# A change to a kernel

A Trainium2 kernel in raw Bass. Each change is traced through the code before it is run; then its result is given, and at the end why.

## The inputs

From the reference program:

~~~python
kernel_name = 'mk_adaln_d2_jaxref_r4_a226e6'
~~~

The reference program's inputs, by name, type and shape:

~~~text
L0_attn_x: float32 [8, 1024, 256]
L0_attn_W_query: float32 [256, 256]
L0_attn_W_key: float32 [256, 256]
L0_attn_W_value: float32 [256, 256]
L0_attn_W_proj: float32 [256, 256]
L0_attn_b_proj: float32 [256]
L0_ffn_W_r: float32 [256, 256]
L0_ffn_W_k: float32 [256, 256]
L0_ffn_W_v: float32 [256, 256]
L0_ffn_mu_r: float32 [256]
L0_ffn_mu_k: float32 [256]
L0_c: float32 [8, 256]
L0_wmod: float32 [256, 1536]
L1_attn_Wq: float32 [256, 256]
L1_attn_Wk: float32 [256, 256]
L1_attn_Wv: float32 [256, 256]
L1_attn_Wo: float32 [256, 256]
L1_ffn_W: float32 [256, 256]
L1_ffn_b: float32 [256]
L1_ffn_lora_down: float32 [4, 100]
L1_ffn_lora_up: float32 [50, 4]
L1_ffn_down_aux: float32 [100, 256]
L1_ffn_up_aux: float32 [256, 50]
L1_c: float32 [8, 256]
L1_wmod: float32 [256, 1536]
~~~

## The kernel

This version passes the check below. Parts that the changes do not touch are left out, as marked.

~~~python
import numpy as np
import concourse.bass as bass
from concourse import mybir
from contextlib import ExitStack
B, T, D = 8, 1024, 256
H, DH = 16, 16
P = 128
NT = T // P
FC = D // P
GH = 4
NG = H // GH
HPT = P // DH
BANK = 512
RING = 4
SMALL = 3
HELD = 4
BLOCKS = T // BANK
HH = H // 2
LAYERS = 2
# ... lines 20 to 33 stand in the diff
    return [(kt, max(0, kt * P - blk * BANK)) for kt in range((blk + 1) * BANK // P)]
def is_diagonal(blk, kt):
    return kt >= blk * (BANK // P)
# ... lines 37 to 44 stand in the diff
    after = {}
# ... lines 46 to 54 stand in the diff
                after.setdefault(n + LAG, []).append(("context", g, blk, kt, q0))
                if kt == (blk + 1) * BANK // P - 1:
                    after.setdefault(n + LAG + 1, []).append(("save", g, blk))
                    for part in range(4 if g % 2 else 3):
                        after.setdefault(n + LAG + 2 + part, []).append(("norm", g, blk, part))
        for item in after.get(n, []):
            items.append((at, item))
# ... lines 62 to 68 stand in the diff
def piece_width(qt, blk):
    return BANK if qt // 4 > blk else (qt % 4 + 1) * P
# ... lines 71 to 77 stand in the diff
        steps += own
# ... lines 79 to 85 stand in the diff
    return sum(80 + piece_width(qt, blk) for qt, blk, _ in step[3])
def max_items(slot):
    steps = [(slot, s) for s in MAX_STEPS[LEAD:]] + [((slot + 1) % 4, s) for s in MAX_STEPS[:LEAD]]
    n = len(MAX_STEPS) - LEAD
    steps[n - 2:n + 4] = [steps[n], steps[n - 2], *steps[n + 1:n + 4], steps[n - 1]]
    total = sum(step_cost(s) for _, s in steps)
    items, at = [], 0.0
    for unit, s in steps:
# ... lines 94 to 96 left out
def spread(start, end, items):
    return [(start + (end - start) * n / len(items), i) for n, i in enumerate(items)]
# ... lines 99 to 102 left out
    items = [(n + lag, kind, n) for kind, lag in zip(kinds, lags) for n in range(4)]
    return spread(start, end, [(kind, n) for _, kind, n in sorted(items, key=lambda x: x[0])])
LN_STEPS = 33
def post_items(unit, at):
    layer = UNITS[unit][1]
    proj = [("proj", unit, n) for n in range(4)]
    norm = [("ln", unit, 1, n) for n in range(LN_STEPS)]
    turned = [("turned", unit, 1, fc, tb) for fc in range(FC) for tb in range(2)]
    items = [(0.002, ("scale", unit, 0))]
# ... lines 112 to 124 left out
    else:
        items += spread(*at["bias2"], [("bias", unit, n) for n in range(4)])
        items += y_items(unit, *at["y1"])
        step = (at["y1"][1] - at["y1"][0]) / 4
# ... lines 129 to 133 left out
def pre_items(unit, at):
    layer = UNITS[unit][1]
    items = [(at["v1"] + 0.01, ("pre_loads", unit))]
    items += spread(*at["ln1"], [("ln", unit, 0, n) for n in range(LN_STEPS)])
    items += spread(*at["turn1"], [("turned", unit, 0, fc, tb) for fc in range(FC) for tb in range(2)])
    kinds, lags = (("qk", "rope", "sum", "hi", "split"), QK_LAGS) if layer else (("qk", "hi", "split"), QK_LAGS[:3])
# ... lines 140 to 146 stand in the diff
         "proj": (0.0850, 0.1350),
         "ln2": (0.1435, 0.1800),
         "turn2": (0.1992, 0.2242),
# ... lines 150 to 187 left out
def merge(others, steps):
    out, steps, pe, dve, ends = [], list(steps), 0.0, 0.0, [0.0] * SMALL
    for p, i in others:
        while steps and (steps[0][0] <= p - WINDOW or (steps[0][0] <= p + WINDOW and dve <= pe + SLACK)):
            if steps[0][1][0] == "rows" and out and out[-1][0] == "half" and i == out[-1][2]:
                break
            if steps[0][1][0] == "rows" and any(o[0] == "half" and o[2] == i for o in out[-4:]):
# ... lines 195 to 208 stand in the diff
            dve += (600, 100, 300, 600)[i[3]]
        elif i[0] == "half":
# ... lines 211 to 217 left out
    return out + [step for _, step in steps]
def step_columns(step):
    return sum(piece_width(qt, blk) for qt, blk, _ in step[4])
WINDOW, SLACK = 0.0070, 10.0
HALVED = ("proj", "gate", "y", "key", "qk", "value")
# ... lines 223 to 229 stand in the diff
    for p, i in others:
        if i[0] in HALVED:
            split.append((p, ("half", i[1], i)))
        split.append((p, i))
    out = merge(split, give_way(max_items(slot), dense, dve_cost, 110000.0, WAY[1]))
# ... lines 235 to 238 left out
FIRST_ITEMS = [i for _, i in sorted([x for x in pre_items(0, LIGHT)], key=lambda x: x[0])] + \
    [(s[0], 0, *s[1:]) for s in MAX_STEPS[:LEAD]]
FIRST_ITEMS = [("x_load", 0, n) for n in range(4)] + FIRST_ITEMS[:1] + [("spill", 0), ("post_loads", 3)] + FIRST_ITEMS[1:]
assert FIRST_ITEMS[4] == ("pre_loads", 0)
LOOP_ITEMS = [(slot, i) for slot in range(4) for i in slot_items(slot)]
LAST_ITEMS = [i for _, i in sorted(post_items(3, LIGHT), key=lambda x: x[0]) if i[0] not in ("post_loads", "x_load")]
TURN_KINDS = ("score", "rows", "proj", "turned", "gate", "key", "y", "qk", "rope", "value")
def events(item):
# ... lines 247 to 253 stand in the diff
        e[f"stack_{item[2]}"] = 1
    if kind == "ln" and item[3] == LN_STEPS - 1:
# ... lines 256 to 271 left out
FIRST = totals(FIRST_ITEMS)
EACH = totals([i for _, i in LOOP_ITEMS])
# ... lines 274 to 278 left out
class Place:
    def __init__(self, section, it=None):
        self.section, self.it, self.counts, self.turns = section, it, {}, {}
    def base(self, kind, first=None, each=None):
        first = FIRST.get(kind, 0) if first is None else first
        each = EACH.get(kind, 0) if each is None else each
        return {"first": lambda: 0, "loop": lambda: self.it * each + first,
                "last": lambda: PAIRS * each + first}[self.section]()
    def own(self, kind):
        return self.counts.get(kind, 0)
    def now(self, kind, more=0, unit=1):
        if self.section == "loop":
            return self.it * (EACH.get(kind, 0) * unit) + (FIRST.get(kind, 0) + self.own(kind) + more) * unit
        return (self.base(kind) + self.own(kind) + more) * unit
    def turn(self):
        return self.own("turn")
    def slot(self, turn=None):
        turn = self.turn() if turn is None else turn
        return (turn if self.section == "first" else FIRST["turn"] + turn) % RING
    def uses(self, turn):
        if self.section == "first":
# ... lines 300 to 314 stand in the diff
        if self.section != "loop":
            return B - 1 if post else 0
# ... lines 317 to 322 left out
def adaln_program(nc, x, c0, c1, wmod0, wmod1, wqkv, wout, bias, wffn, mu, lora, wbase, rope, rows_c, out):
    f32, f16, bf16, i32 = mybir.dt.float32, mybir.dt.float16, mybir.dt.bfloat16, mybir.dt.int32
    ALU = mybir.AluOpType
    ACT = mybir.ActivationFunctionType
    AX = mybir.AxisListType.X
# ... lines 328 to 334 stand in the diff
    with ctx:
        def sb(name, shape, dt=f32):
            return ctx.enter_context(nc.sbuf_tensor(name, shape, dt))
        def sem(name):
            return ctx.enter_context(nc.semaphore(name))
# ... lines 340 to 347 stand in the diff
        ctx_b = sb("ctx_b", [P, BANK])
        ctx_n = sb("ctx_n", [P, BLOCKS, BANK])
        ctxT = sb("ctxT", [P, NG // 2, T])
        region = sb("region", [P, 8 * T])
        mask = sb("mask", [P, BANK], bf16)
        mx = sb("mx", [P, 2, GH * NT, 2])
        mxc = sb("mxc", [P, 2, GH * NT])
        m_hi = sb("m_hi", [GH * NT, 2, P], f16)
        m_lo = sb("m_lo", [GH * NT, 2, P], f16)
# ... lines 357 to 373 left out
        parts = region[:, 2 * T:4 * T].bitcast(f16).rearrange("p (w s t) -> p w s t", w=2, s=2)
# ... lines 375 to 399 left out
        big = ctx.enter_context(nc.psum_tensor("big", [P, RING, BANK], f32))
        ctx_ps = ctx.enter_context(nc.psum_tensor("ctx_ps", [P, BANK], f32))
        small = ctx.enter_context(nc.psum_tensor("small", [P, SMALL, BANK], f32))
        consts_in = sem("consts_in")
        consts_set = sem("consts_set")
        stacks_clear = sem("stacks_clear")
# ... lines 406 to 409 left out
        rows_in = sem("rows_in")
# ... lines 411 to 414 left out
        filled = sem("filled")
        freed = [sem(f"freed_{i}") for i in range(RING)]
        s_filled = sem("s_filled")
        s_freed = sem("s_freed")
# ... lines 419 to 421 left out
        sum_done = sem("sum_done")
        diff_ready = sem("diff_ready")
# ... lines 424 to 430 stand in the diff
        masked = sem("masked")
        pv_done = sem("pv_done")
# ... lines 433 to 442 left out
        v_chain = sem("v_chain")
        g_chain = sem("g_chain")
# ... lines 445 to 454 stand in the diff
            for turn in {at.slot(t): t for t in sorted(turns)}.values():
                wait_emptied(eng, at, turn)
        def sections(eng, step):
            at = Place("first")
# ... lines 459 to 473 left out
        def _(sp):
# ... lines 475 to 486 left out
            def step(at, slot, item):
                kind, unit = item[0], item[1]
                stream, layer = UNITS[unit] if unit < 4 else (0, 0)
                if kind == "spill":
                    sp.wait_ge(pro_v, 7)
                    sp.dma_start(gate_dram.rearrange("b l n -> b (l n)"), gate_raw).then_inc(gates_out, 16)
                    sp.dma_start(weff_dram, w_lin.rearrange("p c n -> p (c n)")).then_inc(gates_out, 16)
# ... lines 494 to 503 stand in the diff
                        sp.wait_ge(y_added, at.now("y_add"))
                        settle(sp)
                    b = at.it * 2 + stream if at.section == "loop" else B - 1
                    src = wout[layer].rearrange("(g p) n -> p g n", p=P)
# ... lines 508 to 510 left out
                    else:
                        sp.dma_start(w_lin, weff_dram.rearrange("p (c n) -> p c n", c=FC)).then_inc(post_loaded, 16)
# ... lines 513 to 516 left out
                    sp.dma_start(bias_bc[:], bias[layer:layer + 1, :].broadcast_to([P, D])).then_inc(post_loaded, 16)
                elif kind == "pre_loads":
                    if at.section != "first":
                        sp.wait_ge(filled, at.now("turn"))
                    sp.dma_start(w_qkv[:], wqkv[layer].rearrange("w (c p) n -> p w c n", p=P)).then_inc(pre_loaded, 16)
                elif kind == "ln" and item[2] == 0 and item[3] == 0 and layer == 1:
                    sp.wait_ge(y_added, at.now("y_add"))
                    sp.dma_start(cos_sb, cos).then_inc(tables_loaded, 16)
                    sp.dma_start(sin_sb, sin).then_inc(tables_loaded, 16)
                elif kind == "parts_save":
# ... lines 527 to 556 stand in the diff
                    b = at.batch(unit, slot, True)
                    n = item[2]
# ... lines 559 to 568 left out
                    sp.dma_start(x_res[:, stream, 2 * n:2 * n + 2],
                                 src.rearrange("(t p) n -> p t n", p=P)[:, 2 * n:2 * n + 2])\
                        .then_inc(x_loaded[stream], 16)
            sections(sp, step)
            sp.wait_ge(stored, 16 * 4 * (PAIRS * 2 + 1))
            sp.wait_ge(x_loaded[0], 16 * 4 * (PAIRS + 1))
        @block.gpsimd
        def _(pool):
            g = nc.gpsimd
            g.memset(ident[:], 0.0).then_inc(g_chain, 1)
            g.memset(mask[:], 0.0).then_inc(g_chain, 1)
            g.memset(v_ones[:], 1.0).then_inc(consts_set, 1)
# ... lines 581 to 583 left out
            g.affine_select(out=ident[:], in_=ident[:], compare_op=ALU.not_equal, fill=1.0, base=0,
                            pattern=[[-1, P]], channel_multiplier=1).then_inc(consts_set, 1)
            g.affine_select(out=mask[:, BANK - P:], in_=mask[:, BANK - P:], compare_op=ALU.is_ge, fill=NEG, base=0,
# ... lines 587 to 593 stand in the diff
                kind, unit = item[0], item[1]
                if kind == "mask":
                    _, g_, blk, kt, q0 = item
                    wait_emptied(pool, at, at.turns["score", g_, blk, kt])
                    settle(pool)
                    diag = probs[:, context_number(slot, g_, blk, kt) % HELD, :, q0:q0 + P]
                    g.affine_select(out=diag, in_=diag, compare_op=ALU.is_ge, fill=0.0, base=0,
                                    pattern=[[0, GH], [1, P]], channel_multiplier=-1).then_inc(masked, 1)
                elif kind == "scale" and item[2] == 0:
                    layer = UNITS[unit][1]
# ... lines 604 to 606 left out
                    g.tensor_tensor(bias_bc[:], bias_bc[:], gates[:, layer], ALU.mult).then_inc(bias_gated, 1)
# ... lines 608 to 610 left out
                elif kind == "bias":
                    stream, layer = UNITS[unit]
# ... lines 613 to 616 left out
                    own = x_res[:, stream, 2 * n:2 * n + 2]
                    g.tensor_tensor(own, own, bias_bc[:].rearrange("p (o n) -> p o n", o=1).broadcast_to([P, 2, D]),
                                    ALU.add).then_inc(biased, 1)
                elif kind == "mix" and item[4] == 0:
                    _, _, fc, tb, _ = item
                    if (fc, tb) == (0, 0):
                        wait_all_emptied(pool, at, [at.turns["turned", unit, 1, c, k] for c in range(FC) for k in range(2)])
# ... lines 624 to 626 left out
                elif kind == "square":
                    _, _, ft, tb = item
                    wait_emptied(pool, at, at.turns["key", unit, ft, tb])
                    own = k_act[:, ft, tb * BANK:(tb + 1) * BANK]
                    g.tensor_tensor(own, own, own, ALU.mult).then_inc(squared, 1)
                elif kind == "sum":
                    _, _, ft, w, tb = item
                    own, n = qk32[:, w, tb * BANK:(tb + 1) * BANK], at.own("sum")
                    wait_emptied(pool, at, at.turns["rope", unit, ft, w, tb])
                    pool.wait_ge(rope_cos_ready, at.now("sum", 1))
                    g.tensor_tensor(own, rope_cos[:, n % 2], rope_sin[:, n % 2], ALU.add).then_inc(sum_done, 1)
                elif kind == "split":
                    _, _, ft, w, tb = item
                    own = qk32[:, w, tb * BANK:(tb + 1) * BANK]
                    pool.wait_ge(hi_ready, at.now("split", 1))
                    hi, lo = (parts[:, w, s, tb * BANK:(tb + 1) * BANK] for s in range(2))
                    g.tensor_tensor(lo, own, hi, ALU.subtract).then_inc(split_done, 1)
                elif kind == "rope":
                    _, _, ft, w, tb = item
# ... lines 646 to 648 left out
                    wait_emptied(pool, at, at.turns["qk", unit, ft, w, tb])
# ... lines 650 to 657 left out
        def _(act):
            s = nc.scalar
            act.wait_ge(consts_in, 16 * n_consts)
            s.activation(silu_e, silu_in, ACT.Exp, scale=-1.0).then_inc(silu_exp, 1)
# ... lines 662 to 679 stand in the diff
                    act.wait_ge(pv_done, at.loops(4 * CONTEXTS) + context_number(slot, g, blk, (blk + 1) * 4 - 1) + 1 + HELD)
                    act.wait_ge(u_read, at.loops(4 * NG * BLOCKS) + n + 1)
                    s.activation(ctx_u[:], ctx_ps[:], ACT.Copy).then_inc(ctx_saved, 1)
                elif kind == "turned":
                    _, _, which, fc, tb = item
                    act.wait_ge(modc_ready, at.now("normed"))
                    wait_filled(act, at)
                    col = which * 2 + fc
                    s.activation(hT[:, fc, 1 + tb * BANK:1 + (tb + 1) * BANK], bank, ACT.Identity,
                                 scale=modc[:, which, col + 4:col + 5], bias=modc[:, which, col:col + 1])\
                        .then_inc(emptied, 1)
                elif kind == "qk":
                    _, _, ft, w, tb = item
# ... lines 693 to 695 left out
                    s.activation(qk32[:, w, tb * BANK:(tb + 1) * BANK], bank, ACT.Copy, scale=SCALE if w == 0 else 1.0)\
                        .then_inc(emptied, 1)
                elif kind == "hi":
                    _, _, ft, w, tb = item
                    if layer:
                        act.wait_ge(sum_done, at.now("sum"))
# ... lines 702 to 708 stand in the diff
                    t = item[3] - (LN_STEPS - NT)
                    if t == 0:
                        act.wait_ge(factors_ready, at.now("normed", 1))
                    ins = s.activation(xn[:, t, :], x_res[:, UNITS[unit][0], t, :], ACT.Identity,
                                       scale=rstd[:, t:t + 1], bias=nmr[:, t:t + 1])
                    if t == NT - 1:
                        ins.then_inc(xn_ready, 1)
                elif kind == "value":
                    _, _, half, n = item
                    wait_filled(act, at)
                    s.activation(v_ones[:, n * 4:(n + 1) * 4, half * HH:(half + 1) * HH, 0:DH],
                                 bank.rearrange("p (t h d) -> p t h d", t=4, h=HH), ACT.Copy).then_inc(emptied, 1)
                elif kind == "gate":
                    n = item[2]
                    wait_filled(act, at)
                    s.activation(r_gate[:, 2 * n:2 * n + 2, :], bank.rearrange("p (t n) -> p t n", t=2), ACT.Tanh,
                                 scale=0.5).then_inc(emptied, 1)
                elif kind == "key":
                    _, _, ft, tb = item
                    wait_filled(act, at)
                    s.activation(k_act[:, ft, tb * BANK:(tb + 1) * BANK], bank, ACT.Relu).then_inc(emptied, 1)
            sections(act, step)
# ... lines 731 to 737 stand in the diff
            dve.sem_inc(pv_done, HELD)
            dve.sem_inc(ctx_saved, 1)
# ... lines 740 to 748 left out
            v.tensor_copy(lora_1, small[0:4, 1, 0:D]).then_inc(pro_v, 1)
            dve.wait_ge(pro_mm, 2)
            v.tensor_copy(lora_2, small[0:50, 1, D:2 * D]).then_inc(pro_v, 1)
# ... lines 752 to 756 left out
            v.tensor_copy(gate_raw[:, 2 * D:], big[0:B, 0, :]).then_inc(v_chain, 1)
# ... lines 758 to 763 left out
            v.tensor_scalar(gate_sgn, gate_sgn, -1.0, None, ALU.add).then_inc(v_chain, 1)
# ... lines 765 to 776 left out
            v.memset(mx[:], 3.0 * NEG).then_inc(v_chain, 1)
# ... lines 778 to 840 left out
            def step(at, slot, item):
                kind, unit = item[0], item[1]
                stream, layer = UNITS[unit] if unit < 4 else (0, 0)
# ... lines 844 to 864 stand in the diff
                    v.tensor_tensor(mxc[:, g % 2, :], mx[:, g % 2, :, 0], mx[:, g % 2, :, 1], ALU.max)\
                        .then_inc(max_ready, 1)
                elif kind == "rows":
# ... lines 868 to 871 left out
                    v.scalar_tensor_tensor(out=m_lo[:, g % 2, :], in0=turned, scalar=-1.0 / MAX_UNIT,
                                           in1=m_hi[:, g % 2, :], op0=ALU.mult, op1=ALU.subtract).then_inc(emptied, 1)
                elif kind == "norm":
                    _, g, blk, part = item
                    n = at.loops(4 * NG * BLOCKS) + slot * NG * BLOCKS + g * BLOCKS + blk + 2
                    own = ctx_b[:].rearrange("p (c r) -> p c r", r=32)
                    pair = ctx_n[:, blk].rearrange("p (c r) -> p c r", r=32)
# ... lines 879 to 891 left out
                elif kind == "proj":
# ... lines 893 to 897 left out
                    v.tensor_tensor(own, own, bank.rearrange("p (t n) -> p t n", t=2), ALU.add).then_inc(emptied, 1)
# ... lines 899 to 940 left out
                    v.tensor_tensor(rope_sin[:, at.own("rope") % 2], bank, sin_sb[:, tb * BANK:(tb + 1) * BANK], ALU.mult)\
# ... lines 942 to 960 left out
        def _(pe):
# ... lines 962 to 977 left out
            last.then_inc(pro_mm, 1)
# ... lines 979 to 986 left out
            last.then_inc(pro_mm, 1)
# ... lines 988 to 991 left out
            def feature_turn(at, w, rhs, ft, tb, first, second):
                if first:
                    wait_bank(pe, at)
                for c in halves(first, second):
                    last = te.matmul(big[:, at.slot(), :], w[:, c, ft * P:(ft + 1) * P],
                                     rhs[:, c, tb * BANK:(tb + 1) * BANK], start=(c == 0), stop=(c == FC - 1))
                if second:
                    last.then_inc(filled, 1)
            def token_turn(at, lhs, w, n, first, second):
                if first:
                    wait_bank(pe, at)
                for t in halves(first, second):
                    for c in range(FC):
                        last = te.matmul(big[:, at.slot(), t * D:(t + 1) * D],
                                         lhs[:, c, (n * 2 + t) * P:(n * 2 + t + 1) * P], w[:, c, :],
                                         start=(c == 0), stop=(c == FC - 1))
                if second:
                    last.then_inc(filled, 1)
            def wait_h(at, unit, which):
                wait_all_emptied(pe, at, [at.turns["turned", unit, which, fc, tb] for fc in range(FC) for tb in range(2)])
                settle(pe)
            def step(at, slot, item):
                kind, unit = item[0], item[1]
                layer = UNITS[unit][1] if unit < 4 else 0
                h_all = hT[:, :, 1:]
                first, second = True, True
                if kind == "half":
                    item, second = item[2], False
                    kind = item[0]
                    started.add(item)
                elif item in started:
# ... lines 1023 to 1052 stand in the diff
                    if kt == 0:
                        pe.wait_ge(ctx_saved, at.loops(4 * NG * BLOCKS) + slot * NG * BLOCKS + g * BLOCKS + blk + 1)
                    if is_diagonal(blk, kt):
                        pe.wait_ge(masked, at.loops(4 * NG * NT) + (slot * NG + g) * NT + kt + 1)
                    else:
                        wait_emptied(pe, at, at.turns["score", g, blk, kt])
                    for h in range(GH):
                        last = te.matmul(ctx_ps[32 * h:32 * h + DH + 1, q0:], v_ones[:, kt, g * GH + h, :],
                                         probs[:, n % HELD, h, q0:], start=(kt == 0), stop=(kt == (blk + 1) * 4 - 1))
                    last.then_inc(pv_done, 1)
                elif kind == "proj":
                    if item[2] == 0 and first:
                        pe.wait_ge(scaled, at.now("scale"))
                        pe.wait_ge(ctx_ready, at.now("ctx_ready", 1))
                    token_turn(at, ctxT, w_out, item[2], first, second)
                elif kind == "turned":
                    _, _, which, fc, tb = item
                    pe.wait_ge(xn_ready, at.now("normed"))
                    wait_bank(pe, at)
                    for j in range(4):
                        last = te.transpose(big[:, at.slot(), j * P:(j + 1) * P],
                                            xn[:, tb * 4 + j, fc * P:(fc + 1) * P], ident[:])
                    last.then_inc(filled, 1)
                elif kind == "qk":
                    _, _, ft, w, tb = item
# ... lines 1078 to 1081 left out
                elif kind == "rope":
                    _, _, ft, w, tb = item
                    wait_emptied(pe, at, at.turns["qk", unit, ft, w, tb])
                    wait_bank(pe, at)
                    te.matmul(big[:, at.slot(), :], perm_sb[:], qk32[:, w, tb * BANK:(tb + 1) * BANK],
                              start=True, stop=True).then_inc(filled, 1)
                elif kind == "value":
# ... lines 1089 to 1096 left out
                    if second:
                        last.then_inc(filled, 1)
# ... lines 1099 to 1124 left out
    unit = np.full((N_MAX, H, T), MAX_UNIT, np.float16)
# ... lines 1126 to 1142 left out
    alibi, zero, one, unit, perm, cos, sin = shape_constants()
# ... lines 1144 to 1167 left out
~~~

## The check

Each version is built for the chip and then run in the instruction-level simulator with its race detector on. The run must end, and the outputs must be finite and agree with the reference within bounds. A version can fail by a data race, a semaphore race, a deadlock, NaN or inf, wrong values, a read of memory that it has not written, or a refusal by the build. The simulator fills memory that was never written with NaN and refuses most reads of bytes that still belong to an earlier tile.

## Change 1, to the kernel above

~~~diff
--- before.py
+++ after.py
@@ -20,14 +20,15 @@
 EPS = 1e-5
 SCALE = 0.25
 NEG = -1e30
-Q_PARTS = (0, 0, 1, 1)
-K_PARTS = (0, 1, 0, 1)
-ROW_ALIBI = len(Q_PARTS) * DH
+HALF = P // 2
+PAIR_N = GH // 2
+CHUNKS = 2
+ROW_ALIBI = 3 * DH
 N_ALIBI = 3
-ROW_MAX = ROW_ALIBI + N_ALIBI
+ROW_MAX = DH
 N_MAX = 2
 MAX_UNIT = 64.0
-K_USED = ROW_MAX + N_MAX
+STACK_DMAS = 2 * (2 * 3 + 1)
 UNITS = ((0, 0), (1, 0), (0, 1), (1, 1))
 PAIRS = B // 2
 def block_tiles(blk):
@@ -37,8 +38,8 @@
 def score_turns(blk):
     out = []
     for kt, q0 in block_tiles(blk):
-        n = {512: 1, 384: 1, 256: 2, 128: 4}[BANK - q0]
-        out += [(kt, q0, tuple(range(h, h + n))) for h in range(0, GH, n)]
+        n = 1 if BANK - q0 > BANK // 2 else PAIR_N
+        out += [(kt, q0, tuple(range(h, h + n))) for h in range(0, PAIR_N, n)]
     return out
 def attention_items():
     turns = [(g, blk, *t) for g in range(NG) for blk in range(BLOCKS) for t in score_turns(blk)]
@@ -46,9 +47,9 @@
     items, at = [], 0.0
     for n in range(len(turns) + LAG + 6):
         if n < len(turns):
-            g, blk, kt, q0, heads = turns[n]
-            items.append((at, ("score", g, blk, kt, q0, heads)))
-            at += len(heads) * (BANK - q0)
+            g, blk, kt, q0, pairs = turns[n]
+            items.append((at, ("score", g, blk, kt, q0, pairs)))
+            at += CHUNKS * len(pairs) * (BANK - q0)
             if n + 1 == len(turns) or turns[n + 1][:3] != turns[n][:3]:
                 if is_diagonal(blk, kt):
                     items.append((at, ("mask", g, blk, kt, q0)))
@@ -62,7 +63,7 @@
             if item[0] == "context":
                 at += 4 * (BANK - item[4])
     return [(p / at, i) for p, i in items]
-LAG = 4
+LAG = 2
 QK_LAGS = (0.0, 1.2, 2.6, 2.8, 4.7)
 MAX_BANKS = (((0, 0, 0), (2, 0, P)), ((1, 0, 0), (5, 1, 2 * P)), ((3, 0, 0),), ((4, 0, 0),), ((4, 1, 0), (6, 1, P)),
              ((5, 0, 0),), ((6, 0, 0),), ((7, 0, 0),), ((7, 1, 0),))
@@ -71,7 +72,7 @@
 def max_steps():
     steps = []
     for g in range(NG):
-        own = [("max", g, h, pieces) for h in range(GH) for pieces in MAX_BANKS]
+        own = [("max", g, h, pieces) for h in range(PAIR_N) for pieces in MAX_BANKS]
         if g:
             own[1:1] = [("join", g - 1)]
             own.insert(3, ("rows", g - 1))
@@ -79,7 +80,7 @@
     return steps + [("join", NG - 1), ("rows", NG - 1)]
 MAX_STEPS = max_steps()
 MAX_N = len([s for s in MAX_STEPS if s[0] == "max"]) // NG
-LEAD = MAX_N + 11
+LEAD = MAX_N + 6
 def step_cost(step):
     if step[0] != "max":
         return {"rows": 350, "join": 60}[step[0]]
@@ -140,7 +141,8 @@
     for ft in range(FC):
         items += [(p, (kind, unit, ft, n // 2, n % 2)) for p, (kind, n) in staggered(*at[f"qk{ft}"], kinds, lags)]
         items += [(at[f"qk{ft}"][1] + 0.01, ("parts_save", unit, ft))]
-    items += [(at["stack0"], ("stack_load", unit, 0))]
+    items += [(at["stack0"], ("stack_load", unit, 0)), (at["stack0"] + 0.004, ("stack_load", unit, 1))]
+    items += [(max(0.77, at["qk1"][1] + 0.026), ("stack_load", unit, 2))]
     items += spread(*at["v0"], [("value", unit, 0, n) for n in range(2)])
     return items
 LIGHT = {"v1": 0.0500,
@@ -195,14 +197,14 @@
                 break
             step = steps.pop(0)[1]
             if step[0] == "max":
-                pe = max(pe, ends[-SMALL]) + step_columns(step) * 0.42
-                dve = max(dve, pe + 100) + step_columns(step) * 1.04 + 70
+                pe = max(pe, ends[-1]) + step_columns(step) * 0.42
+                dve = max(dve, pe + 100) + 2 * (step_columns(step) * 1.04 + 70)
                 ends.append(dve)
             else:
                 dve += 350
             out.append(step)
         if i[0] == "score":
-            pe += len(i[5]) * (BANK - i[4]) * 0.42
+            pe += CHUNKS * len(i[5]) * (BANK - i[4]) * 0.42
         elif i[0] == "context":
             pe += 70 + (BANK - i[4]) * 1.67
         elif i[0] == "norm":
@@ -223,7 +225,7 @@
 def slot_items(slot):
     before, behind = (slot - 1) % 4, (slot + 1) % 4
     at = LIGHT if UNITS[before][1] else HEAVY
-    dense = [(0.03, ("stack_load", slot, 1))] + spread(at["v1"], at["v1"] + 0.01, [("value", slot, 1, n) for n in range(2)])
+    dense = [(0.006, ("stack_load", slot, 3))] + spread(at["v1"], at["v1"] + 0.01, [("value", slot, 1, n) for n in range(2)])
     dense += post_items(before, at) + pre_items(behind, at)
     others = sorted(give_way(attention_items(), dense, pe_cost, 158000.0, WAY[0]) + dense, key=lambda x: x[0])
     split = []
@@ -247,7 +249,9 @@
     kind = item[0]
     e = {"item": 1, kind: 1}
     if kind in TURN_KINDS:
-        e["turn"] = 1
+        e["turn"] = 2 if kind == "score" else 1
+    if kind == "max":
+        e["max"] = 2
     if kind == "rows":
         e[f"rows_{item[2] % 2}"] = 1
     if kind == "stack_load":
@@ -300,15 +304,15 @@
             return turn // RING
         n = (FIRST["turn"] + turn) // RING
         return (self.it * (EACH["turn"] // RING) if self.section == "loop" else PAIRS * (EACH["turn"] // RING)) + n
-    def small(self):
-        return (self.own("max") + (0 if self.section == "first" else FIRST["max"])) % SMALL
+    def small(self, parity):
+        return (self.own("max") + parity + (0 if self.section == "first" else FIRST["max"])) % SMALL
     def loops(self, each):
         return self.it * each
     def done(self, item):
         if item[0] in TURN_KINDS:
             self.turns[item] = self.turn()
             if item[0] == "score":
-                self.turns[item[:4]] = self.turn()
+                self.turns[item[:4]] = self.turn() + 1
         for k, n in events(item).items():
             self.counts[k] = self.counts.get(k, 0) + n
     def batch(self, unit, slot, post):
@@ -328,7 +332,7 @@
     down_t, down_aux, up_t, up_aux_t = lora
     perm, cos, sin = rope
     alibi_rows, zero_rows, one_rows, unit_rows = rows_c
-    parts_dram = nc.dram_tensor("parts_dram", (2, FC, 2, P, T), f16, kind="Internal").ap()
+    parts_dram = nc.dram_tensor("parts_dram", (2, H, 2, DH, T), f16, kind="Internal").ap()
     gate_dram = nc.dram_tensor("gate_dram", (B, LAYERS, 2 * D), f32, kind="Internal").ap()
     weff_dram = nc.dram_tensor("weff_dram", (P, FC * D), f32, kind="Internal").ap()
     ctx = ExitStack()
@@ -340,8 +344,8 @@
         x_res = sb("x_res", [P, 2, NT, D])
         xn = sb("xn", [P, NT, D])
         hT = sb("hT", [P, FC, T + 1])
-        stack_q = sb("stack_q", [P, H, T], f16)
-        stack_k = sb("stack_k", [P, H, T], f16)
+        stack_q = sb("stack_q", [P, CHUNKS, HH, T], f16)
+        stack_k = sb("stack_k", [P, CHUNKS, HH, T], f16)
         v_ones = sb("v_ones", [P, NT, H, DH + 1])
         probs = sb("probs", [P, HELD, GH, BANK])
         ctx_u = sb("ctx_u", [P, BANK])
@@ -424,7 +428,7 @@
         modc_ready = sem("modc_ready")
         split_done = sem("split_done")
         parts_saved = sem("parts_saved")
-        stacked = [sem("stacked_0"), sem("stacked_1")]
+        stacked = [sem(f"stacked_{g}") for g in range(NG)]
         rope_cos_ready = sem("rope_cos_ready")
         max_ready = sem("max_ready")
         rows_sent = [sem("rows_sent_0"), sem("rows_sent_1")]
@@ -445,10 +449,13 @@
         waits_taken = sem("waits_taken")
         def settle(eng):
             eng.sem_inc(waits_taken, 1)
-        def wait_filled(eng, at):
-            eng.wait_ge(filled, at.now("turn", 1))
-        def wait_bank(eng, at):
-            eng.wait_ge(freed[at.slot()], at.uses(at.turn()) + 1)
+        def wait_filled(eng, at, more=0):
+            eng.wait_ge(filled, at.now("turn", 1 + more))
+        def rows_of(parity):
+            return slice(parity * HALF, (parity + 1) * HALF)
+        def wait_bank(eng, at, more=0):
+            turn = at.turn() + more
+            eng.wait_ge(freed[at.slot(turn)], at.uses(turn) + 1)
         def wait_emptied(eng, at, turn):
             eng.wait_ge(freed[at.slot(turn)], at.uses(turn) + 2)
         def wait_all_emptied(eng, at, turns):
@@ -494,10 +501,10 @@
                     sp.wait_ge(gates_out, 32)
                     sp.wait_ge(pro_v, 8)
                     sp.wait_ge(stacks_clear, 2)
-                    for half in range(2):
-                        heads = slice(half * HH, (half + 1) * HH)
-                        sp.dma_start(stack_q[ROW_ALIBI:ROW_MAX, heads], one_rows[:, heads]).then_inc(rows_in, 16)
-                        sp.dma_start(stack_k[ROW_MAX:K_USED, heads], unit_rows[:, heads]).then_inc(rows_in, 16)
+                    for parity in range(2):
+                        a, m = parity * HALF + ROW_ALIBI, parity * HALF + ROW_MAX
+                        sp.dma_start(stack_q[a:a + N_ALIBI, 0], one_rows[:, 0:HH]).then_inc(rows_in, 16)
+                        sp.dma_start(stack_k[m:m + N_MAX, 1], unit_rows[:, 0:HH]).then_inc(rows_in, 16)
                     sp.wait_ge(rows_in, 64)
                 elif kind == "post_loads":
                     if at.section != "first":
@@ -527,30 +534,45 @@
                     ft = item[2]
                     sp.wait_ge(split_done, at.now("split"))
                     for w in range(2):
-                        sp.dma_start(parts_dram[w, ft].rearrange("s p t -> p s t"), parts[:, w])\
-                            .then_inc(parts_saved, 16)
+                        for s in range(2):
+                            sp.dma_start(parts_dram[w, ft * HH:(ft + 1) * HH, s], parts[:, w, s])\
+                                .then_inc(parts_saved, 16)
                 elif kind == "stack_load":
-                    half = item[2]
+                    g = item[2]
                     if at.section != "first":
                         sp.wait_ge(filled, at.now("turn"))
                         settle(sp)
-                    sp.wait_ge(parts_saved, at.now("parts_save", 0, 32))
-                    for w, (stack, order) in enumerate(((stack_q, Q_PARTS), (stack_k, K_PARTS))):
-                        for r, s in enumerate(order):
-                            sp.dma_start(stack[r * DH:(r + 1) * DH, half * HH:(half + 1) * HH, :],
-                                         parts_dram[w, half, s].rearrange("(h d) t -> d h t", d=DH))\
-                                .then_inc(stacked[half], 16)
-                    heads = slice(half * HH, (half + 1) * HH)
-                    sp.dma_start(stack_k[ROW_ALIBI:ROW_MAX, heads], (zero_rows if layer else alibi_rows)[:, heads])\
-                        .then_inc(stacked[half], 16)
-                    sp.dma_start(stack_q[ROW_MAX:K_USED, heads], zero_rows[0:N_MAX, heads]).then_inc(stacked[half], 16)
+                    sp.wait_ge(parts_saved, at.now("parts_save", 0, 64))
+                    to = slice(g * PAIR_N, (g + 1) * PAIR_N)
+                    for parity in range(2):
+                        r = parity * HALF
+                        q_src, k_src = (parts_dram[w, g * GH:(g + 1) * GH]
+                                        .rearrange("(n two) s d t -> two s d n t", two=2)[parity] for w in range(2))
+                        q_both, k_both = (parts_dram[w, g * GH:(g + 1) * GH]
+                                          .rearrange("(n two) s d t -> two (s d) n t", two=2)[parity] for w in range(2))
+                        sp.dma_start(stack_q[r:r + 2 * DH, 0, to], q_both).then_inc(stacked[g], 16)
+                        sp.dma_start(stack_k[r:r + DH, 0, to], k_src[0]).then_inc(stacked[g], 16)
+                        sp.dma_start(stack_k[r + DH:r + 3 * DH, 0, to], k_both).then_inc(stacked[g], 16)
+                        sp.dma_start(stack_q[r + 2 * DH:r + 3 * DH, 0, to], q_src[0]).then_inc(stacked[g], 16)
+                        sp.dma_start(stack_k[r + ROW_ALIBI:r + ROW_ALIBI + N_ALIBI, 0, to],
+                                     (zero_rows if layer else alibi_rows)
+                                     .rearrange("r (n two) t -> two r n t", two=2)[parity, :, to])\
+                            .then_inc(stacked[g], 16)
+                    for parity in range(2):
+                        r = parity * HALF
+                        for w, stack in enumerate((stack_q, stack_k)):
+                            lo = parts_dram[w, g * GH:(g + 1) * GH].rearrange("(n two) s d t -> two s d n t", two=2)
+                            sp.dma_start(stack[r:r + DH, 1, to], lo[parity, 1]).then_inc(stacked[g], 16)
                 elif kind == "rows":
                     g = item[2]
                     wait_emptied(sp, at, at.turn())
-                    for r, m in enumerate((m_hi, m_lo)):
-                        sp.dma_start(stack_q[ROW_MAX + r:ROW_MAX + r + 1, g * GH:(g + 1) * GH, :]
-                                     .rearrange("r h (q t) -> r (h q) t", t=P), m[:, g % 2, :])\
-                            .then_inc(rows_sent[g % 2], 16)
+                    for parity in range(2):
+                        for r, m in enumerate((m_hi, m_lo)):
+                            row = parity * HALF + ROW_MAX + r
+                            sp.dma_start(stack_q[row:row + 1, 1, g * PAIR_N:(g + 1) * PAIR_N, :]
+                                         .rearrange("r h (q t) -> r (h q) t", t=P),
+                                         m[parity * PAIR_N * NT:(parity + 1) * PAIR_N * NT, g % 2, :])\
+                                .then_inc(rows_sent[g % 2], 16)
                 elif kind == "store":
                     sp.wait_ge(y_added, at.now("y_add"))
                     settle(sp)
@@ -587,7 +609,7 @@
                             pattern=[[-1, P]], channel_multiplier=1).then_inc(consts_set, 1)
             pool.wait_ge(consts_set, 4)
             pool.wait_ge(ctx_ready, 1)
-            g.memset(stack_k[P // 2:], 0.0).then_inc(stacks_clear, 1)
+            g.memset(stack_k[:], 0.0).then_inc(stacks_clear, 1)
             pool.wait_ge(stacks_clear, 2)
             pool.wait_ge(consts_in, 16 * n_consts)
             def step(at, slot, item):
@@ -662,18 +684,22 @@
             def step(at, slot, item):
                 kind, unit = item[0], item[1]
                 layer = UNITS[unit][1] if unit < 4 else 0
-                if kind in TURN_KINDS and kind not in ("rows", "proj", "rope", "y"):
+                if kind in TURN_KINDS and kind not in ("score", "rows", "proj", "rope", "y"):
                     bank, emptied = big[:, at.slot(), :], freed[at.slot()]
                 if kind == "score":
-                    _, g, blk, kt, q0, heads = item
+                    _, g, blk, kt, q0, pairs = item
                     n = context_number(slot, g, blk, kt)
-                    if heads[0] == 0:
+                    if pairs[0] == 0:
                         act.wait_ge(pv_done, at.loops(4 * CONTEXTS) + n + 1)
-                    wait_filled(act, at)
                     width = BANK - q0
-                    s.activation(probs[:, n % HELD, heads[0]:heads[-1] + 1, q0:],
-                                 bank[:, 0:len(heads) * width].rearrange("p (h q) -> p h q", h=len(heads)), ACT.Exp)\
-                        .then_inc(emptied, 1)
+                    for parity in range(2):
+                        turn = at.turn() + parity
+                        heads = slice(2 * pairs[0] + parity, 2 * pairs[-1] + parity + 1, 2)
+                        wait_filled(act, at, parity)
+                        s.activation(probs[:, n % HELD, heads, q0:],
+                                     big[:, at.slot(turn), 0:len(pairs) * width]
+                                     .rearrange("p (h q) -> p h q", h=len(pairs)), ACT.Exp)\
+                            .then_inc(freed[at.slot(turn)], 1)
                 elif kind == "save":
                     _, g, blk = item
                     n = slot * NG * BLOCKS + g * BLOCKS + blk
@@ -702,7 +728,7 @@
                     else:
                         wait_emptied(act, at, at.turns["qk", unit, ft, w, tb])
                     if at.section != "first" or ft:
-                        act.wait_ge(parts_saved, at.now("parts_save", 0, 32))
+                        act.wait_ge(parts_saved, at.now("parts_save", 0, 64))
                     s.activation(parts[:, w, 0, tb * BANK:(tb + 1) * BANK], qk32[:, w, tb * BANK:(tb + 1) * BANK],
                                  ACT.Copy).then_inc(hi_ready, 1)
                 elif kind == "ln" and item[3] >= LN_STEPS - NT:
@@ -731,7 +757,7 @@
         @block.vector
         def _(dve):
             v = nc.vector
-            v.memset(stack_q[P // 2:], 0.0).then_inc(stacks_clear, 1)
+            v.memset(stack_q[:], 0.0).then_inc(stacks_clear, 1)
             for bank in freed:
                 dve.sem_inc(bank, 1)
             dve.sem_inc(s_freed, SMALL)
@@ -844,21 +870,22 @@
                 if kind in ("rows", "proj", "rope", "y"):
                     bank, emptied = big[:, at.slot(), :], freed[at.slot()]
                 if kind == "max":
-                    _, _, g, h, pieces = item
-                    dve.wait_ge(s_filled, at.now("max", 1))
-                    for n, (qt, blk, col) in enumerate(pieces):
-                        width = piece_width(qt, blk)
-                        held = small[:, at.small(), col:col + width]
-                        to = mx[:, g % 2, h * NT + qt, blk:blk + 1]
-                        if qt // 4 > blk:
-                            ins = v.reduce_max(to, held, AX)
-                        else:
-                            if n == 0:
-                                settle(dve)
-                            ins = v.tensor_tensor_reduce(
-                                out=held, in0=held, in1=mask[:, BANK - width:],
-                                scale=1.0, scalar=3.0 * NEG, op0=ALU.add, op1=ALU.max, accum_out=to)
-                    ins.then_inc(s_freed, 1)
+                    _, _, g, pair, pieces = item
+                    for parity in range(2):
+                        dve.wait_ge(s_filled, at.now("max", 1 + parity))
+                        for n, (qt, blk, col) in enumerate(pieces):
+                            width = piece_width(qt, blk)
+                            held = small[:, at.small(parity), col:col + width]
+                            to = mx[:, g % 2, (parity * PAIR_N + pair) * NT + qt, blk:blk + 1]
+                            if qt // 4 > blk:
+                                ins = v.reduce_max(to, held, AX)
+                            else:
+                                if n == 0:
+                                    settle(dve)
+                                ins = v.tensor_tensor_reduce(
+                                    out=held, in0=held, in1=mask[:, BANK - width:],
+                                    scale=1.0, scalar=3.0 * NEG, op0=ALU.add, op1=ALU.max, accum_out=to)
+                        ins.then_inc(s_freed, 1)
                 elif kind == "join":
                     g = item[2]
                     dve.wait_ge(s_freed, at.now("max", SMALL))
@@ -1023,30 +1050,43 @@
                     first = False
                     started.discard(item)
                 if kind == "max":
-                    _, _, g, h, pieces = item
-                    if (h, pieces) == (0, MAX_BANKS[0]) and g % 2 == 0:
-                        pe.wait_ge(stacked[g // 2], at.now(f"stack_{g // 2}", 0, 160))
-                    pe.wait_ge(s_freed, at.now("max", 1))
-                    for qt, blk, col in pieces:
+                    _, _, g, pair, pieces = item
+                    if (pair, pieces) == (0, MAX_BANKS[0]):
+                        pe.wait_ge(stacked[g], at.now(f"stack_{g}", 0, 16 * STACK_DMAS))
+                    pe.wait_ge(s_freed, at.now("max", 2))
+                    settle(pe)
+                    for n, (qt, blk, col) in enumerate(pieces):
                         width = piece_width(qt, blk)
-                        last = te.matmul(small[:, at.small(), col:col + width],
-                                         stack_q[:, g * GH + h, qt * P:(qt + 1) * P],
-                                         stack_k[:, g * GH + h, blk * BANK:blk * BANK + width], start=True, stop=True)
-                    last.then_inc(s_filled, 1)
+                        for parity in range(2):
+                            rows = rows_of(parity)
+                            last = te.matmul(small[:, at.small(parity), col:col + width],
+                                             stack_q[rows, 0, g * PAIR_N + pair, qt * P:(qt + 1) * P],
+                                             stack_k[rows, 0, g * PAIR_N + pair, blk * BANK:blk * BANK + width],
+                                             start=True, stop=True)
+                            if n == len(pieces) - 1:
+                                last.then_inc(s_filled, 1)
                 elif kind == "rows":
                     pe.wait_ge(max_ready, at.now("rows", 1))
                     wait_bank(pe, at)
                     te.transpose(big[0:GH * NT, at.slot(), 0:P], mxc[:, item[2] % 2, :], ident[:]).then_inc(filled, 1)
                 elif kind == "score":
-                    _, g, blk, kt, q0, heads = item
-                    if (blk, kt, heads[0]) == (0, 0, 0):
-                        pe.wait_ge(rows_sent[g % 2], at.now(f"rows_{g % 2}", 0, 32))
+                    _, g, blk, kt, q0, pairs = item
+                    if (blk, kt, pairs[0]) == (0, 0, 0):
+                        pe.wait_ge(rows_sent[g % 2], at.now(f"rows_{g % 2}", 0, 64))
                     wait_bank(pe, at)
-                    for j, h in enumerate(heads):
-                        last = te.matmul(big[:, at.slot(), j * (BANK - q0):(j + 1) * (BANK - q0)],
-                                         stack_k[:, g * GH + h, kt * P:(kt + 1) * P],
-                                         stack_q[:, g * GH + h, blk * BANK + q0:(blk + 1) * BANK], start=True, stop=True)
-                    last.then_inc(filled, 1)
+                    wait_bank(pe, at, 1)
+                    settle(pe)
+                    width = BANK - q0
+                    for j, pair in enumerate(pairs):
+                        for c in range(CHUNKS):
+                            for parity in range(2):
+                                rows = rows_of(parity)
+                                last = te.matmul(big[:, at.slot(at.turn() + parity), j * width:(j + 1) * width],
+                                                 stack_k[rows, c, g * PAIR_N + pair, kt * P:(kt + 1) * P],
+                                                 stack_q[rows, c, g * PAIR_N + pair, blk * BANK + q0:(blk + 1) * BANK],
+                                                 start=(c == 0), stop=(c == CHUNKS - 1))
+                                if (j, c) == (len(pairs) - 1, CHUNKS - 1):
+                                    last.then_inc(filled, 1)
                 elif kind == "context":
                     _, g, blk, kt, q0 = item
                     n = context_number(slot, g, blk, kt)
~~~

### Trace

1. Hunks in order.
 - Constants: HALF=64, PAIR_N=2, CHUNKS=2, ROW_ALIBI=48, ROW_MAX=16, STACK_DMAS=14.
 - `score_turns` and `attention_items`: items hold head pairs. LAG goes 4→2.
 - `max_steps`: 2 pairs per group. LEAD = MAX_N+6.
 - `stack_load` splits into four groups at new times.
 - `merge`, `events`: a score is two turns, a max counts two.
 - `small(parity)`; `done` stores the later turn.
 - `parts_dram` reshaped; stacks become [P,2,8,T]; `stacked` becomes four semaphores.
 - Wait helpers take `more`.
 - SP loads, Pool and DVE memsets, ACT score, DVE max, PE max and score are rewritten.

2. Score turn counts. blk 0 widths 512, 384, 256, 128 give 2+2+1+1=6 items; blk 1 gives 2·4+6=14. That is 20 per group, 80 per slot, 160 turns. The old count was 152 per slot. Over four slots the difference is 32, so divisibility by RING=4 is unchanged. `slot` and `uses` keep their arithmetic.

3. Max counts. MAX_BANKS has 9 entries, so MAX_N=18 and LEAD=24. FIRST takes 18 max of g0, then max, join, max, rows, max, max: 22 max, counted 44. EACH is 72·2·4=576, a multiple of SMALL=3, so `(own + parity + FIRST) % SMALL` continues across trips. PE waits `s_freed >= now("max", 2)`. On the first trip that is 2 against a preset of 3; on the second it is 4, needing one DVE release, that of bank 0. Use 3 (parity 1 of the second item) takes bank 0, as needed. DVE waits `now("max", 1 + parity)` and releases once per parity. Join waits for every max before it (`SMALL` plus the count). Consistent.

4. Do two row tiles meet in one PSUM bank? Rows 0-63 and 64-127 are different row tiles, and the Trainium skill's PSUM page says two row tiles must not access one bank at once. Max sends parity 0 and 1 to consecutive indices mod 3. Score sends them to `at.slot(at.turn() + parity)`, consecutive mod 4. Reuse of a bank by the other parity sits behind `s_freed` or `wait_bank(pe, at)` and `wait_bank(pe, at, 1)`, each of which needs the reader's release. No bank is shared.

5. Accumulation flags. For each j and parity, chunk 0 has start=True and chunk 1 accumulates. The next j's start clears bits over the bank, but the earlier columns' group has already finished in that bank, and only bits are cleared. The interleaved parity writes another bank. Sound.

6. Operand contents. Chunk 0 pairs q rows hi, lo, hi, ones with k rows hi, hi, lo, alibi. Chunk 1 pairs q lo and the two max rows with k lo and the unit rows at 16-17. Rows 51-63 of chunk 0 and 18-63 of chunk 1 are zero from the full memsets, and `spill` waits `stacks_clear` 2 before any row is loaded. Max reads chunk 0 only and omits lo·lo, which is small and only shifts the stabiliser. The old zeroing of the max rows is dropped; chunk 1 is never read by max, so nothing stale enters there.

7. Head mapping. Head 2n+parity sits at pair n. mx row `(parity * PAIR_N + pair) * NT + qt` matches the rows DMA, where 16 source partitions per parity become (h q). ACT's `heads = slice(2*p0+parity, 2*p1+parity+1, 2)` gives heads 0,2 and 1,3 for (0,1), and one head for a single pair. The `alibi_rows` rearrangement uses the same split. They agree.

8. DMA totals. `stack_load`: 5 per parity plus 2 per parity is 14, i.e. 224, as PE waits. `parts_save`: 2·2=4, i.e. 64, as both waits say. Rows: 4, i.e. 64. `spill`: 4 DMAs, `rows_in` 64. All match.

9. Shapes. `q_both` is [32,2,T] and its (s d) merges with stride T. `parts[:, w, s]` is [128,T] against [8,16,T]. Would the builder refuse that? The passing rows DMA already pairs [1,32,128] with [32,128], so strict equality is not demanded; a split of the partition dim is a new case, and the printed lines do not settle it. Starts 0 and 64 with 64 rows suit the PE array.

10. Overwriting live stacks. Groups 0 and 1 load at stack0 (value left out) and +0.004, group 2 at 0.77 or later, group 3 at 0.006 of the next slot. SP waits `filled >= now("turn")`, covering all earlier PE turns; PE matmuls complete in order, which covers earlier max reads too. Group 2 scores end near 0.74 unwarped, before 0.77. Group 3 scores lie wholly in the earlier slot. parts_dram ft=1 is next rewritten after qk1, while PE has passed `stacked[3]` at max g3, near 0.43. Ordered.

11. Must rows(g) precede score(g) in the item list? Per-pair cost is 4608+12·80=5568, a group 11136, the total 46184, and LEAD's share 14074. Rows 1 starts near 0.217 and rows 2 near 0.467. Rows 3, after the fixed swap with four next-slot max steps, comes near 0.742. A group of attention costs 18432+18432=36864 of 147456, with up to 1536 of context deferred by LAG=2, so scores 1, 2 and 3 start near 0.240, 0.490 and 0.740. Rows 3 is therefore about level with score 3, where the old figures were about 0.713 and 0.729. If it landed later, `rows_sent` would be satisfied by rows 1.

12. Does that close? The positions then pass through `give_way` with different loads and through `merge` with a ±0.007 window. `give_way` and WAY are left out, so the order cannot be decided from the printed lines. The chosen 0.77 for group 2 does fit a schedule where score 2 ends before that point. This stays open as the main risk.

13. ACT and probs. `pairs[0] == 0` waits `pv_done >= n+1`, with HELD=4 preset. Context follows its score by 2 items, so score n never needs a context queued behind it. Mask and context wait on the last parity-1 turn; the ACT queue is strict FIFO, so earlier writes of that kt are complete. The last norm is at LAG+5, inside the loop's LAG+6 bound.

14. Memsets now cover the lower halves of the stacks. Prologue views that might alias them are left out; Pool still waits `ctx_ready` first and DVE's memset leads its queue. No printed line shows an alias. Space is unchanged: 2·8 equals the former 16.

15. Weighing. Counts, banks, mapping and loads agree. The riskiest new access is the pair of row tiles writing together, closed by separate slots and both `wait_bank` calls. Rows 3 against score 3 is undecided. A pass is the more likely forecast.

Verdict before the run: it passes the check (chance of passing: 66 in 100).

### Result

The version failed with a semaphore race.

~~~text
SemaphoreRace: The program ends on core 0 but no engine of the core is ordered after these semaphore increments. Wait for each on core 0 before the program ends (a plain Pool drain also waits for Pool's own DMAs):
  semaphore $130 stacked_2: SP (I-843) (incremented it to 3664), SP (I-844) (incremented it to 3680), SP (I-845) (incremented it to 3696), 6 more, and last SP (I-852) (incremented it to 3808)
~~~

## Trying a fix

The message says that at the end of the program no engine is ordered after SP's last increments of stacked_2, up to 3808. One `stack_load` of group 2 adds 14 * 16 = 224, and 3808 is 17 loads: one in FIRST_ITEMS and one in each of 4 * PAIRS = 16 slots. `pre_items(behind, at)` loads ahead, so slot 3 of the last trip loads unit 0 again. PE's early MAX_STEPS[:LEAD], 24 steps, reach group 0 and the start of group 1, so `stacked[0]` and `stacked[1]` are waited for; group 2's first max belongs to a slot that never comes. Group 3 loads in its own slot. The change's third `stack_load` set this off. A wait for all 17 loads is needed; SP's closing waits already serve such lookahead loads.

~~~diff
--- before.py
+++ after.py
@@ -595,4 +595,5 @@
             sp.wait_ge(stored, 16 * 4 * (PAIRS * 2 + 1))
             sp.wait_ge(x_loaded[0], 16 * 4 * (PAIRS + 1))
+            sp.wait_ge(stacked[2], 16 * STACK_DMAS * (4 * PAIRS + 1))
         @block.gpsimd
         def _(pool):
~~~

The new wait asks for 16 * 14 * 17 = 3808, exactly the last value in the message, so every listed increment is ordered before SP ends. A wrong load count would deadlock, but the message confirms the total. SP has issued all these DMAs before it waits. The message names no other semaphore. What remains is a fault that this one hid, such as wrong values; the run reaching its end makes a race less likely. Chance of passing: 88 in 100.

The patched version passed the check.

The run confirms that the closing wait orders the last load, and no hidden race or wrong value showed; the patched version was not run on a chip. The patch cures the fault and gives up no part of the change: it only adds a wait at the end of SP's program, and the unread load is still issued. In the forecast, "A wrong load count would deadlock" holds only for a count too high; one too low would leave increments unordered.

## Why change 1 failed

The rule comes from the message: every semaphore increment by a DMA must be ordered before some engine at program end. It decides the case because a load issued one slot ahead has its only wait in its consumer, here `pe.wait_ge(stacked[g], ...)` at the first max of group g.

The kernel before had two halves: half 0 was waited for by the led group 0, and half 1 was loaded in its own slot.

The trace in hindsight. Step 8 checked the amount per load, "14, i.e. 224, as PE waits", closed with "All match", and assumed that every load meets a wait. It never counted loads against waits over the whole program. Step 10 asked whether a load overwrites live rows, not who waits for the final one. Step 15's "Counts, banks, mapping and loads agree" rests on the same gap.

Step 3 already had LEAD = 24 and the four max of group 1 at its end. With `("stack_load", unit, 2)` placed in `pre_items` and the wait moved to `stacked[g]`, the missing consumer could be read off. The printed tail of SP's program, with `sp.wait_ge(x_loaded[0], ...)`, shows that another prefetch had been given an explicit closing wait and that `stacked` had none.

Steps 11 and 12 left rows 3 against score 3 open as the main risk. The patched version adds only the closing wait and passed, so no race appeared there in the simulator.

To carry over. When a change moves a prefetched load or splits it across more semaphores, check that some engine is ordered after every increment of the final trip, most simply by a wait that is actually executed. A prefetch whose consumer lies past the program's end needs a closing wait of its own unless something else already orders an engine after it, or it must not be issued.
